# First layer norm applied by one engine instead of two, with renamed expert and lane variables, arena offsets written from named sizes, and shorter event and index expressions in the sort and store code

A Trainium2 kernel in raw Bass, reviewed for correctness before it was run.

## The reference

~~~python
import numpy as np
import jax
import jax.numpy as jnp
def _softmax(x, axis=-1):
    return jax.nn.softmax(x, axis=axis)
def _gelu(x):
    return jax.nn.gelu(x, approximate=True)
def _silu(x):
    return jax.nn.silu(x)
def _sigmoid(x):
    return jax.nn.sigmoid(x)
def _layernorm(x, axis=-1, eps=1e-05):
    m = jnp.mean(x, axis=axis, keepdims=True)
    v = jnp.var(x, axis=axis, keepdims=True)
    return (x - m) / jnp.sqrt(v + eps)
def _scatter_add(tgt, idx, src, axis=0):
    return tgt.at[idx].add(src)
def _segment_sum(src, seg, n):
    return jax.ops.segment_sum(src, seg, n)
kernel_name = 'mk_gnn_ffn_d1_gnn_r8_130099'
def setup_inputs(seed: int=0):
    np.random.seed(seed)
    _w = jnp.asarray
    def _rec_inputs():
        import jax
        import jax.numpy as jnp
        _gk = jax.random.key(seed)
        x = -0.0006008 + 1.001 * jax.random.normal(jax.random.fold_in(_gk, 1), (6250, 256), jnp.float32)
        _s = jax.random.randint(jax.random.fold_in(_gk, 2), (50000,), 0, 6250, jnp.int32)
        _d = jax.random.randint(jax.random.fold_in(_gk, 3), (50000,), 0, 6250, jnp.int32)
        _loop = jnp.arange(6250, dtype=jnp.int32)
        src = jnp.concatenate([_s, _d, _loop])
        dst = jnp.concatenate([_d, _s, _loop])
        _o = jnp.argsort(dst, stable=True)
        src = src[_o]
        dst = dst[_o]
        return (x, src, dst)
    x, src, dst = _rec_inputs()
    def _L0_gnn_setup():
        import jax, jax.numpy as jnp
        import numpy as np
        N_NODES = 1250
        N_EDGES = 20000
        D = 256
        P = 2.0
        key = jax.random.key(seed)
        k1, k2, k3, k4 = jax.random.split(key, 4)
        X = jax.random.normal(k1, (N_NODES, D), dtype=jnp.float32)
        edge_index = jax.random.randint(k2, (2, N_EDGES), 0, N_NODES, dtype=jnp.int64)
        scale = 1.0 / np.sqrt(D)
        W_root = jax.random.normal(k3, (D, D), dtype=jnp.float32) * scale
        W_neigh = jax.random.normal(k4, (D, D), dtype=jnp.float32) * scale
        b = jnp.zeros((D,), dtype=jnp.float32)
        return {'X': X, 'edge_index': edge_index, 'W_root': W_root, 'W_neigh': W_neigh, 'b': b}
    _L0_gnn_all = _L0_gnn_setup()
    _L0_gnn_in = {k: v for k, v in _L0_gnn_all.items() if k in ('W_root', 'W_neigh', 'b')}
    del _L0_gnn_all
    def _L0_ffn_setup():
        import jax, jax.numpy as jnp
        import numpy as np
        E, D, H, TOP_K = (6, 256, 256, 2)
        ROUTER_H = D // 2
        key = jax.random.key(seed)
        ks = jax.random.split(key, 12)
        s = 1.0 / np.sqrt(D)
        sh = 1.0 / np.sqrt(H)
        sr = 1.0 / np.sqrt(ROUTER_H)
        return {'features': jax.random.normal(ks[0], (8, 512, D), dtype=jnp.float32), 'router_w1': jax.random.uniform(ks[1], (D, ROUTER_H), jnp.float32, -s, s), 'router_b1': jnp.zeros((ROUTER_H,), jnp.float32), 'router_w2': jax.random.uniform(ks[2], (ROUTER_H, E), jnp.float32, -sr, sr), 'router_b2': jnp.zeros((E,), jnp.float32), 'expert_w1': jax.random.uniform(ks[3], (E, D, H), jnp.float32, -s, s), 'expert_b1': jnp.zeros((E, H), jnp.float32), 'expert_w2': jax.random.uniform(ks[4], (E, H, H), jnp.float32, -sh, sh), 'expert_b2': jnp.zeros((E, H), jnp.float32), 'expert_w3': jax.random.uniform(ks[5], (E, H, D), jnp.float32, -sh, sh), 'expert_b3': jnp.zeros((E, D), jnp.float32)}
    _L0_ffn_all = _L0_ffn_setup()
    _L0_ffn_in = {k: v for k, v in _L0_ffn_all.items() if k in ('router_w1', 'router_b1', 'router_w2', 'router_b2', 'expert_w1', 'expert_b1', 'expert_w2', 'expert_b2', 'expert_w3', 'expert_b3')}
    del _L0_ffn_all
    return {'x': x, 'src': src, 'dst': dst, 'L0_gnn_W_root': _L0_gnn_in['W_root'], 'L0_gnn_W_neigh': _L0_gnn_in['W_neigh'], 'L0_gnn_b': _L0_gnn_in['b'], 'L0_ffn_router_w1': _L0_ffn_in['router_w1'], 'L0_ffn_router_b1': _L0_ffn_in['router_b1'], 'L0_ffn_router_w2': _L0_ffn_in['router_w2'], 'L0_ffn_router_b2': _L0_ffn_in['router_b2'], 'L0_ffn_expert_w1': _L0_ffn_in['expert_w1'], 'L0_ffn_expert_b1': _L0_ffn_in['expert_b1'], 'L0_ffn_expert_w2': _L0_ffn_in['expert_w2'], 'L0_ffn_expert_b2': _L0_ffn_in['expert_b2'], 'L0_ffn_expert_w3': _L0_ffn_in['expert_w3'], 'L0_ffn_expert_b3': _L0_ffn_in['expert_b3']}
def reference(x, src, dst, L0_gnn_W_root, L0_gnn_W_neigh, L0_gnn_b, L0_ffn_router_w1, L0_ffn_router_b1, L0_ffn_router_w2, L0_ffn_router_b2, L0_ffn_expert_w1, L0_ffn_expert_b1, L0_ffn_expert_w2, L0_ffn_expert_b2, L0_ffn_expert_w3, L0_ffn_expert_b3):
    import jax
    import jax.numpy as jnp
    def _L0_gnn_ref(X, edge_index, W_root, W_neigh, b):
        import jax, jax.numpy as jnp
        import numpy as np
        N_NODES = 1250
        N_EDGES = 20000
        D = 256
        P = 2.0
        n = X.shape[0]
        row, col = (edge_index[0], edge_index[1])
        ones = jnp.ones((row.shape[0],), dtype=X.dtype)
        deg = jax.ops.segment_sum(ones, row, num_segments=n)
        denom = jnp.maximum(deg, 1.0)[:, None]
        neigh_sum = jax.ops.segment_sum(X[col], row, num_segments=n)
        neigh_mean = neigh_sum / denom
        H = jax.nn.relu(X @ W_root + neigh_mean @ W_neigh + b)
        diffs = jnp.abs(H[row] - H[col]) ** P
        gg = jax.ops.segment_sum(diffs, row, num_segments=n) / denom
        return jnp.tanh(gg)
    def _L0_ffn_ref(features, router_w1, router_b1, router_w2, router_b2, expert_w1, expert_b1, expert_w2, expert_b2, expert_w3, expert_b3):
        import jax, jax.numpy as jnp
        import numpy as np
        E, D, H, TOP_K = (6, 256, 256, 2)
        ROUTER_H = D // 2
        rh = jax.nn.relu(features @ router_w1 + router_b1)
        expert_logits = jax.nn.softmax(rh @ router_w2 + router_b2, axis=-1)
        top_w, top_i = jax.lax.top_k(expert_logits, TOP_K)
        routing_weights = jax.nn.softmax(top_w, axis=-1)
        h1 = jax.nn.relu(jnp.einsum('bsd,edh->bseh', features, expert_w1) + expert_b1)
        h2 = jax.nn.relu(jnp.einsum('bseh,ehf->bsef', h1, expert_w2) + expert_b2)
        expert_out = jnp.einsum('bsef,efo->bseo', h2, expert_w3) + expert_b3
        sel = jnp.take_along_axis(expert_out, top_i[:, :, :, None], axis=2)
        combined = jnp.sum(sel * routing_weights[..., None], axis=2)
        return combined
    edge_index = jnp.stack([src, dst])
    x = x + _L0_gnn_ref(_layernorm(x, axis=-1), edge_index, L0_gnn_W_root, L0_gnn_W_neigh, L0_gnn_b)
    x = x + _L0_ffn_ref(_layernorm(x, axis=-1)[None], L0_ffn_router_w1, L0_ffn_router_b1, L0_ffn_router_w2, L0_ffn_router_b2, L0_ffn_expert_w1, L0_ffn_expert_b1, L0_ffn_expert_w2, L0_ffn_expert_b2, L0_ffn_expert_w3, L0_ffn_expert_b3)[0]
    return x
_drawn_inputs = setup_inputs
def setup_inputs(seed=0):
    import zlib
    import numpy as np
    out = dict(_drawn_inputs(seed))
    spreads = {'L0_gnn_b': (0.0, 0.1),
     'L0_ffn_router_b1': (0.0, 0.1),
     'L0_ffn_router_b2': (0.0, 0.1),
     'L0_ffn_expert_b1': (0.0, 0.767),
     'L0_ffn_expert_b2': (0.0, 0.325),
     'L0_ffn_expert_b3': (0.0, 0.1)}
    factors = {}
    for name, (base, spread) in spreads.items():
        noise = np.random.default_rng([zlib.crc32(name.encode()), seed]).standard_normal(out[name].shape)
        drawn = base * np.exp(spread * noise) if base else spread * noise
        out[name] = jnp.asarray(drawn.astype(out[name].dtype))
    for name, factor in factors.items():
        out[name] = (out[name] * factor).astype(out[name].dtype)
    return out
~~~

## The kernel before

This version passed the check below.

Parts that the change does not touch are left out, as marked.

~~~python
from contextlib import ExitStack
import concourse.bass as bass
from concourse import mybir
F32 = mybir.dt.float32
F16 = mybir.dt.float16
I32 = mybir.dt.int32
U32 = mybir.dt.uint32
ALU = mybir.AluOpType
ACT = mybir.ActivationFunctionType
AX_X = mybir.AxisListType.X
P = 128
EPS = 1e-5
SQUARES = 6
HOTS = 6
BANKS = 4
LAG = 3
TOP_PAD = 8
GROUP = 4
class Lane:
    def __init__(self, sem):
        self.sem, self.value = sem, 0
    def add(self, by):
        self.value += by
        return (self, self.value)
class Queue:
    def __init__(self, lane):
        self.steps, self.lane, self.seen = [], lane, {}
    def put(self, issue, after=(), lane=None, by=1):
# ... lines 29 to 35 left out
        return lane.add(by)
    def dma(self, lane, out, in_, after=()):
        return self.put(lambda e: e.dma_start(out, in_), after, lane, 16)
    def prepare(self, issue, after=()):
# ... lines 40 to 50 left out
def gnn_moe_kernel(nc, x, src, dst, w_root, w_neigh, b_gnn, rw1, rb1, rw2, rb2,
                   ew1, eb1, ew2, eb2, ew3, eb3, out):
    N, D = x.shape
    E = src.shape[0]
    NE, _, HID = ew1.shape
    RH = rw1.shape[1]
    KD = D // P
    KH = HID // P
    NB = -(-N // P)
    LAST = N - (NB - 1) * P
    FULL, TAIL = divmod(E, P)
    T = FULL + (TAIL > 0)
    C = 8
    TC = -(-T // C)
    TW = C * TC
    R8 = 8
    RT = P // R8
    GG = -(-((TC * P + NB * (R8 - 1)) // R8) // P)
    HI = GG * R8
    NT = ((E + C * NB * (R8 - 1)) // R8 + NB * (RT - 1)) // RT
    NTR = -(-NT // R8) * R8
    SPARE_ROW = NTR * RT
    TJ = -(-NT // P)
    W1 = D + 2
    W2 = 2 * D
    CODE = 256
    HALF = 1024
    with ExitStack() as ctx:
        def sb(name, shape, dt=F32):
            return ctx.enter_context(nc.sbuf_tensor(name, shape, dt))
        def lane(name):
            return Lane(ctx.enter_context(nc.semaphore(name)))
        xn_table = nc.dram_tensor("xn_table", [NB * P, D], F32, kind="Internal").ap()
        h_table = nc.dram_tensor("h_table", [NB * P, D], F32, kind="Internal").ap()
        edge_list = nc.dram_tensor("edge_list", [SPARE_ROW + C * GG * P, R8], F32, kind="Internal").ap()
        block_of = nc.dram_tensor("block_of", [1, P * TJ], I32, kind="Internal").ap()
# ... lines 87 to 90 left out
        SLOTS = 24
        arena = sb("arena", [P, SLOTS * W1 + 2 * D])
        BT = 8
# ... lines 94 to 111 left out
        HR = 3
        hot_h = [take(TW // 2).bitcast(F16) for _ in range(HR)]
        shifted = [take(TW) for _ in range(2)] + [arena[:, (4 + i) * TW:(5 + i) * TW] for i in range(3)]
        SR = len(shifted)
# ... lines 116 to 149 left out
        ps = [ctx.enter_context(nc.psum_tensor(f"ps{i}", [P, 512], F32)) for i in range(8)]
# ... lines 151 to 261 left out
        v = dve.put(lambda e: e.tensor_scalar(low3, slot_i, R8 - 1, None, ALU.bitwise_and))
        v = dve.put(lambda e: e.tensor_scalar(slot_i, slot_i, 10, 3, ALU.logical_shift_right,
                                              ALU.logical_shift_left), after=[v])
        dve.put(lambda e: e.tensor_copy(lane_of, lane_i), after=[v])
# ... lines 266 to 268 left out
        for c in range(1, C):
            v = dve.put(lambda e, c=c: e.tensor_tensor(before[:, c, :], before[:, c - 1, :], nrow[:, c - 1, :],
                                                       ALU.add), after=[v])
        v = dve.put(lambda e: e.tensor_tensor(rows_b, before[:, C - 1, :], nrow[:, C - 1, :], ALU.add), after=[v])
        v = dve.put(lambda e: e.tensor_scalar(small_i[:, 0, :], rows_b, float(RT - 1), None, ALU.add), after=[v])
        v = dve.put(lambda e: e.tensor_scalar(small_i[:, 1, :], small_i[:, 0, :], 4, None, ALU.logical_shift_right),
                    after=[v])
        v = dve.put(lambda e: e.tensor_copy(nt_f, small_i[:, 1, :]), after=[v])
        v_end = dve.put(lambda e: e.tensor_tensor_scan(end_f, nt_f, nt_f, 0.0, ALU.add, ALU.bypass), after=[v])
        v = dve.put(lambda e: e.tensor_tensor(start_f, end_f, nt_f, ALU.subtract), after=[v_end])
        v = dve.put(lambda e: e.tensor_scalar(start_f, start_f, float(RT), None, ALU.mult), after=[v])
        v = dve.put(lambda e: e.tensor_tensor(move, before, start_f.unsqueeze(1).to_broadcast([P, C, NB]), ALU.add),
                    after=[v])
        v_mv = dve.put(lambda e: e.tensor_tensor(move, move, row0, ALU.subtract), after=[v, v_r0])
        dve.put(lambda e: e.tensor_copy(row_at[:, :, 0:NB], row0))
        dve.put(lambda e: e.tensor_tensor(row_at[:, :, NB:NB + 1], row0[:, :, NB - 1:NB], nrow[:, :, NB - 1:NB], ALU.add))
        v = dve.put(lambda e: e.tensor_copy(jump[:, :, 0:1], move[:, :, 0:1]), after=[v_mv])
        v = dve.put(lambda e: e.tensor_tensor(jump[:, :, 1:NB], move[:, :, 1:NB], move[:, :, 0:NB - 1], ALU.subtract),
                    after=[v])
        for c in range(C):
            v_plan = dve.put(lambda e, c=c: e.tensor_scalar(
                jump[:, c, NB:NB + 1], move[:, c, NB - 1:NB], -1.0, float(SPARE_ROW + c * GG * P),
                ALU.mult, ALU.add), after=[v])
        at = 0
        def carve(n):
            nonlocal at
            at += n
            return big[:, at - n:at]
        lists = carve(C * HI).rearrange("p (c h) -> p c h", c=C)
        lowpart = carve(2 * HI).rearrange("p (c h) -> p c h", c=2)
# ... lines 299 to 302 left out
        code_f = carve(TW)
        is_col_b = carve(BT * HI // 2).bitcast(F16).rearrange("p (m t) -> p m t", t=BT)
        sorting_end = at
        cleared = {}
        def clear_piece(c):
# ... lines 308 to 337 left out
        BY_ACT = 6
        v_code = dve.put(lambda e: e.tensor_copy(code_f, high), after=[v_col, t_place[NB - 1]])
        clear_piece(0)
        for k in range(TW // BT):
            c, t = divmod(k, TC // BT)
            cols, r = slice(k * BT, (k + 1) * BT), k % 2
            old = [t_sort[k - 2]] if k >= 2 else []
            def across(a, m, cols=cols):
                return a[:, cols].unsqueeze(1).to_broadcast([P, m, BT])
            is_col = (is_col_a, is_col_b)[r]
            v_c = dve.put(lambda e, a=across(col_of, HI), is_col=is_col: e.tensor_tensor(
# ... lines 349 to 352 left out
            for u in range(BY_ACT):
                a_ = act.put(lambda e, r=r, u=u, cols=cols, is_col=is_col: e.activation(
                    hot_col[:, r, 0, :, u], is_col[:, :, u], ACT.Copy,
                    scale=code_f[:, cols.start + u:cols.start + u + 1]), after=[v_c, v_code] + old)
            made.append(a_)
            for i, part, u in ((0, high, BY_ACT), (1, low, 0)):
                made.append(dve.put(lambda e, r=r, i=i, u=u, a=across(part, HI), is_col=is_col: e.tensor_tensor(
                    hot_col[:, r, i, :, u:BT], is_col[:, :, u:BT], a[:, :, u:BT], ALU.mult), after=[v_c] + old))
            col_read[k] = made[1:]
            for u in range(BT):
                t_sort[k] = pe.put(lambda e, c=c, r=r, u=u, first=(t == 0 and u == 0), last=(t == TC // BT - 1 and u == BT - 1):
                                   e.matmul(ps[4 + c % 2][:, 0:2 * HI], hot_lane[:, r, :, u],
                                            hot_col[:, r, :, :, u].rearrange("p a m -> p (a m)"), start=first, stop=last),
                                   after=made + ([v_list[c - 2]] if c >= 2 else []))
            if t == 1 and c:
                send_chunk(c - 1)
            if k == 2:
                for c_ in range(C):
                    v_dest[c_] = list_rows_of(c_)
                z_node = dve.put(lambda e: e.memset(node[:, NB - 1, :], 0.0), after=[v_dest[C - 1]])
                l_x = lane("l_x")
                sp.dma(l_x, node[:, 0:NB - 1, :], x[0:(NB - 1) * P, :].rearrange("(b p) d -> p b d", p=P),
                       after=[z_node, t_place[NB - 1]])
                got_x = sp.dma(l_x, node[0:LAST, NB - 1, :], x[(NB - 1) * P:N, :])
        send_chunk(C - 1)
        v_place = v_list[C - 1]
        assert TJ * NB <= 4 * D
        seen = tmp[:, :, :].rearrange("p a n -> p (a n)")[:, 0:TJ * NB].rearrange("p (j b) -> p j b", b=NB)
        v = dve.put(lambda e: e.tensor_tensor(seen, end_f.unsqueeze(1).to_broadcast([P, TJ, NB]),
                                              seg_k[:, :].unsqueeze(2).to_broadcast([P, TJ, NB]), ALU.is_le),
                    after=[v_end, c_segk])
        v = dve.put(lambda e: e.tensor_reduce(seg[:, :], seen, AX_X, ALU.add), after=[v])
        v = dve.put(lambda e: e.tensor_scalar(seg[:, :], seg[:, :], float(NB - 1), None, ALU.min), after=[v])
        v_seg = dve.put(lambda e: e.tensor_scalar(seg_i[:, :], seg[:, :], float(W2), None, ALU.mult), after=[v])
        l_seg = lane("l_seg")
        seg_out = sp.dma(l_seg, block_of.rearrange("a (p j) -> p (a j)", p=P), seg_i[:, :], after=[v_seg])
        got_offs = sp.dma(l_seg, offs[:, :], block_of, after=[seg_out])
        def layer_norm_steps(stat_events, b0=0, n=NB):
            var, root, quot = (nsc[:, i, b0:b0 + n] for i in range(3))
            v0 = dve.put(lambda e: e.tensor_scalar(var, mv[:, b0:b0 + n, 1], EPS, None, ALU.add), after=stat_events)
            a0 = act.put(lambda e: e.activation(root, var, ACT.Sqrt), after=[v0])
            yield a0
            v1 = dve.put(lambda e: e.reciprocal(quot, root), after=[a0])
            v1 = dve.put(lambda e: e.tensor_tensor(quot, quot, var, ALU.mult), after=[v1])
            v1 = dve.put(lambda e: e.tensor_tensor(root, root, quot, ALU.add), after=[v1])
            v1 = dve.put(lambda e: e.tensor_scalar(root, root, 0.5, None, ALU.mult), after=[v1])
            yield dve.put(lambda e: e.reciprocal(rstd[:, b0:b0 + n], root), after=[v1])
        stat = [dve.put(lambda e, b=b: e.bn_stats(stats[:, b, :], node[:, b, :]), after=[got_x]) for b in range(NB)]
        v = [dve.put(lambda e, b=b: e.bn_aggr(mv[:, b, :], stats[:, b, :]), after=[stat[b]]) for b in range(NB)]
        _, v_rstd = layer_norm_steps(v)
        shift1 = nsc[:, 0, :]
        v_shift1 = dve.put(lambda e: e.scalar_tensor_tensor(shift1, mv[:, :, 0], -1.0, rstd[:, :], ALU.mult, ALU.mult),
                           after=[v_rstd])
        l_tab = lane("l_tab")
        CH = 7
        xn_at = {}
        def root_product(b):
            for j in range(KD):
                pe.put(lambda e, b=b, j=j: e.matmul(ps[6 + b % 2][:, 0:D], lhs[:, b % 2, j * P:(j + 1) * P],
                                                    wg[:, j, :], start=(j == 0), stop=False),
                       after=[moved[b], got_wg] + ([r_at[b - 2]] if b >= 2 else []))
            prod[b] = pe.put(lambda e, b=b: e.matmul(ps[6 + b % 2][:, 0:D], ones[0:1, :], bg[:, :],
                                                     start=False, stop=True))
            r_at[b] = act.put(lambda e, b=b: e.activation(node[:, b, :], ps[6 + b % 2][:, 0:D], ACT.Copy),
                              after=[prod[b], xn_written])
        for b in range(NB):
            if b % 2:
                xn_at[b] = act.put(lambda e, b=b: e.activation(
                    node[:, b, :], node[:, b, :], ACT.Identity, bias=shift1[:, b:b + 1], scale=rstd[:, b:b + 1]),
                    after=[v_shift1])
            else:
                xn_at[b] = dve.put(lambda e, b=b: e.tensor_scalar(
                    node[:, b, :], node[:, b, :], mv[:, b, 0:1], rstd[:, b:b + 1], ALU.subtract, ALU.mult),
                    after=[v_rstd])
            if b % CH == CH - 1 or b == NB - 1:
                b0 = b - b % CH
                xn_written = sp.dma(l_tab, xn_table[b0 * P:(b + 1) * P, :].rearrange("(b p) d -> p b d", p=P),
                                    node[:, b0:b + 1, :], after=[xn_at[b], xn_at[b - 1]])
        turned, moved, prod, r_at = {}, {}, {}, {}
        def root_block(b):
            if b < NB:
                for j in range(KD):
                    turned[b] = pe.put(lambda e, j=j: e.transpose(ps[4 + b % 2][:, j * P:(j + 1) * P],
                                                                  node[:, b, j * P:(j + 1) * P], ident[:, :]),
                                       after=[xn_at[b], c_id] + ([moved[b - 2]] if b >= 2 else []))
                moved[b] = act.put(lambda e: e.activation(lhs[:, b % 2, 0:D], ps[4 + b % 2][:, 0:D], ACT.Copy),
                                   after=[turned[b]] + ([prod[b - 2]] if b >= 2 else []))
            if b:
# ... lines 441 to 443 left out
        tiles_of = edge_list[0:NT * RT, :].rearrange("(k u) e -> k (u e)", u=RT)
        listed = sp.dma(l_list, loaded_tiles[:, 0:whole, :],
                        tiles_of[0:whole * P, :].rearrange("(j p) q -> p j q", p=P), after=[scattered, v_dest[C - 1]])
        if rest:
            listed = sp.dma(l_list, loaded_tiles[0:rest, whole, :], tiles_of[whole * P:NT, :])
        per = 512 // P
        for j in range(TJ):
            n = min(P, NT - j * P)
            t_list = pe.put(lambda e, j=j, n=n: e.transpose(
                ps[j // per][:, (j % per) * P:(j % per) * P + n], loaded_tiles[0:n, j, :], ident[0:n, 0:n]),
                after=[listed, v_place])
# ... lines 455 to 463 left out
        l_row = [lane(f"l_row{i}") for i in range(SLOTS)]
        def edge_pass(table, table_written, width, first, cleared, square, beside=None):
            ring = SLOTS - SQUARES if square else SLOTS
            hot_at, got, squared, summed, added, place_of = {}, {}, {}, {}, {}, {}
# ... lines 468 to 517 left out
        HD = 3
# ... lines 519 to 561 left out
        XT = tile0[-1]
        CB, CT = max(len(c) for c in chunks), max(tiles_in)
        assert CT <= P
        W12 = KD * HID + KH * HID + 2 * KH
        REC = W12 + KH * D + D
        at = 0
        def carve(*shape, dt=F32):
            nonlocal at
            n = 1
# ... lines 571 to 583 left out
        NBR = 2 * NE * KH + 1
        bias_rows = carve(P)[0:NBR, :]
        row_b2 = carve(NE)[0:1, :]
        bias_cols = carve(NBR)
        br1 = bias_cols[:, 2 * NE * KH:NBR]
        xn = [carve(GROUP, D) for _ in range(2)]
        xnT = [carve(GROUP, KD, P) for _ in range(2)]
        rh = carve(GROUP * P)
        logits = carve(NB, TOP_PAD)
        gate = carve(2, NB)
        y_row = carve(2, NB, dt=U32)
        shift = carve(NB)
        lane_no = carve(1)
        routed = -(-at // W2)
        tok = carve(XT, dt=U32)
        rec_at = carve(XT, dt=I32)
        top, top_i, pick = (carve(CB, TOP_PAD) for _ in range(3))
        scal = carve(6, CB)
        chosen = carve(2, CB)
        picked = carve(2, NE * CB)
        member, total, cumul, place = (carve(NE * CB) for _ in range(4))
        spot, lane_f, tile_f = (carve(2, CB) for _ in range(3))
        spot_i, part_i = (carve(2 * CB, dt=I32) for _ in range(2))
        ex = carve(8, NE)
        ex_i = carve(NE, dt=I32)
        tile_hot = carve(CB * CT).bitcast(F16)
        past = carve(CT, NE - 1)
        sorting = -(-at // W2)
        row_b3 = carve(NE * D)[0:1, :]
        record_clear = [-(-(at + (ex_ + 1) * REC) // W2) for ex_ in range(NE)]
        records = carve(NE, REC)
        records_flat = records.rearrange("p a b -> p (a b)")
        loaded = -(-at // W2)
        xT = carve(2, KD * P)
        h1, h2 = carve(KH * P), carve(KH * P)
        YB, YG, XR = 3, 6, 4
        y_out = carve(YB, D)
        y_in = carve(YG, D)
        assert at <= NB * W2
        wbuf = arena[:, 0:2 * W12].rearrange("p (r w) -> p r w", r=2)
        xg = arena[:, 2 * W12:2 * W12 + XR * D].rearrange("p (r d) -> p r d", r=XR)
        lane_hot = arena[:, 4 * 4 * D:4 * 4 * D + CB * P // 2].bitcast(F16).rearrange("p (b m) -> p b m", b=CB)
        assert 4 * 4 * D + CB * P <= SLOTS * W1 + 2 * D and 2 * W12 + XR * D <= 4 * 4 * D
        xn_at, xn_out, turned2, moved2, rh_at, log_ps, log_at, xnT_read = ({} for _ in range(8))
        sorted_at, gate_at, ready = {}, {}, {}
        l_xn = [lane("l_xn0"), lane("l_xn1")]
        l_ew = lane("l_ew")
        l_rw = lane("l_rw")
        def load_router():
            clear = [x1_at[routed]]
            sp.dma(l_rw, r1, rw1.rearrange("(k p) n -> p k n", p=P), after=clear)
            sp.dma(l_rw, r2, rw2)
            sp.dma(l_rw, bias_rows[0:NE * KH, :], eb1.rearrange("e (k p) -> (e k) p", p=P))
            sp.dma(l_rw, bias_rows[NE * KH:2 * NE * KH, :], eb2.rearrange("e (k p) -> (e k) p", p=P))
            sp.dma(l_rw, bias_rows[2 * NE * KH:NBR, :], rb1.rearrange("(a n) -> a n", a=1))
            ready["rw"] = sp.dma(l_rw, row_b2, rb2.rearrange("(a n) -> a n", a=1))
            t = pe.put(lambda e: e.transpose(ps[5][:, 0:NBR], bias_rows, ident[0:NBR, 0:NBR]),
                       after=[ready["rw"], sums2])
            ready["bias"] = act.put(lambda e: e.activation(bias_cols, ps[5][:, 0:NBR], ACT.Copy), after=[t])
            ready["pad"] = dve.put(lambda e: e.memset(logits, -1e30), after=clear)
            ready["token"] = pool.put(lambda e: e.iota(lane_no, [[0, 1]], base=0, channel_multiplier=1,
                                                       allow_small_or_imprecise_dtypes=True), after=clear)
        def load_expert(ex_):
            if ex_ == 0:
                sp.dma(l_ew, row_b3, eb3.rearrange("(a e) n -> a (e n)", a=1), after=[x1_at[record_clear[0]]])
            for at_, a in ((0, ew1), (KD * HID, ew2), (W12, ew3)):
                ready["ew"] = sp.dma(l_ew, records[:, ex_, at_:at_ + KH * D].rearrange("p (k n) -> p k n", k=KH),
                                     a[ex_].rearrange("(k p) n -> p k n", p=P), after=[x1_at[record_clear[ex_]]])
        def spread_biases():
            b3_at = {}
            clear = [x1_at[loaded]]
            assert loaded < NB - 5
            for i in range(2):
                a = act.put(lambda e, i=i: e.activation(
                    records[:, :, W12 - 2 * KH + i * KH:W12 - KH + i * KH],
                    bias_cols[:, i * NE * KH:(i + 1) * NE * KH].rearrange("p (e k) -> p e k", e=NE), ACT.Copy),
                    after=clear + [ready["bias"]])
            for ex_ in range(NE):
                t = pe.put(lambda e, ex_=ex_: e.matmul(ps[ex_ % 2][:, 0:D], ones[0:1, :],
                                                       row_b3[:, ex_ * D:(ex_ + 1) * D], start=True, stop=True),
                           after=[ready["ew"], sums2] + ([b3_at[ex_ - 2]] if ex_ >= 2 else []))
                b3_at[ex_] = act.put(lambda e, ex_=ex_: e.activation(
                    records[:, ex_, W12 + KH * D:REC], ps[ex_ % 2][:, 0:D], ACT.Copy), after=[t])
            ready["records"] = b3_at[NE - 1]
        scale_at = {}
        def route(g, done):
            blocks = groups[g]
            b0, n = blocks[0], len(blocks)
            if g not in scale_at:
                z = max(h for h in range(g, len(groups)) if groups[h][-1] <= done)
                span = groups[z][-1] + 1 - b0
                scale_at.update((h, None) for h in range(g, z + 1))
                for b in range(b0, b0 + span):
                    v = dve.put(lambda e, b=b: e.bn_aggr(mv[:, b, :], stats[:, b, :]), after=[stat[b]])
                rest = layer_norm_steps([v], b0, span)
                next(rest)
                yield
                v = next(rest)
                v = dve.put(lambda e: e.scalar_tensor_tensor(
                    shift[:, b0:b0 + span], mv[:, b0:b0 + span, 0], -1.0, rstd[:, b0:b0 + span], ALU.mult, ALU.mult),
                    after=[v])
                scale_at.update((h, v) for h in range(g, z + 1))
# ... lines 686 to 727 left out
        def sort_chunk(s):
# ... lines 729 to 760 left out
            for c in range(2):
                v_is = dve.put(lambda e, c=c: e.tensor_tensor(
                    is_[c], iota[:, 0:NE].unsqueeze(2).to_broadcast(by_expert),
                    chosen[:, c, 0:n].unsqueeze(1).to_broadcast(by_expert), ALU.is_equal), after=[v])
            v_m = dve.put(lambda e: e.tensor_tensor(mem, is_[0], is_[1], ALU.add), after=[v_is])
            t_b = pe.put(lambda e: e.matmul(ps[7][:, 0:NE * n], below[:, :], member[:, 0:NE * n],
                                            start=True, stop=True), after=[v_m, sums2] + was)
            t_a = pe.put(lambda e: e.matmul(ps[7][:, 256:256 + NE * n], ones[:, :], member[:, 0:NE * n],
                                            start=True, stop=True))
            yield
            v = dve.put(lambda e: e.tensor_scalar(s_w1, s_w2, 1.0, None, ALU.add), after=[a])
            v = dve.put(lambda e: e.reciprocal(gate[:, 0, b0:b0 + n], s_w1), after=[v])
            gate_at[s] = dve.put(lambda e: e.tensor_tensor(gate[:, 1, b0:b0 + n], s_w2, gate[:, 0, b0:b0 + n],
                                                           ALU.mult), after=[v])
            v = dve.put(lambda e: e.tensor_copy(total[:, 0:NE * n], ps[7][:, 256:256 + NE * n]), after=[t_a])
            v = dve.put(lambda e: e.tensor_tensor_scan(cumul[:, 0:NE * n], total[:, 0:NE * n], total[:, 0:NE * n],
                                                       0.0, ALU.add, ALU.bypass), after=[v])
            prev, own, tiles, upto_t, first_t, off = (ex[:, i, :] for i in range(6))
            yield
            v = dve.put(lambda e: e.memset(prev[:, 0:1], 0.0), after=[v])
            v = dve.put(lambda e: e.tensor_copy(prev[:, 1:NE], cum[:, 0:NE - 1, n - 1]), after=[v])
            v = dve.put(lambda e: e.tensor_tensor(own, cum[:, :, n - 1], prev, ALU.subtract), after=[v])
            v = dve.put(lambda e: e.tensor_scalar(ex_i, own, float(P - 1), None, ALU.add), after=[v])
            v = dve.put(lambda e: e.tensor_scalar(ex_i, ex_i, 7, None, ALU.logical_shift_right), after=[v])
            v = dve.put(lambda e: e.tensor_copy(tiles, ex_i), after=[v])
            v = dve.put(lambda e: e.tensor_tensor_scan(upto_t, tiles, tiles, 0.0, ALU.add, ALU.bypass), after=[v])
            v = dve.put(lambda e: e.tensor_tensor(first_t, upto_t, tiles, ALU.subtract), after=[v])
            v = dve.put(lambda e: e.scalar_tensor_tensor(off, first_t, float(P), prev, ALU.mult, ALU.subtract),
                        after=[v])
            yield
            v = dve.put(lambda e: e.tensor_tensor(plc, cum, tot, ALU.subtract), after=[v])
            v = dve.put(lambda e: e.tensor_tensor(plc, plc, off.unsqueeze(2).to_broadcast(by_expert), ALU.add),
                        after=[v])
            v = dve.put(lambda e: e.tensor_tensor(place[:, 0:NE * n], place[:, 0:NE * n], ps[7][:, 0:NE * n],
                                                  ALU.add), after=[v, t_b])
            for c in range(2):
                v_p = dve.put(lambda e, c=c: e.tensor_tensor(is_[c], is_[c], plc, ALU.mult), after=[v])
            for c in range(2):
                v = dve.put(lambda e, c=c: e.tensor_reduce(spot[:, c, 0:n], is_[c].rearrange("p a b -> p b a"),
                                                           AX_X, ALU.add), after=[v_p])
            spots = spot_i.rearrange("p (c b) -> p c b", c=2)[:, :, 0:n]
            parts = part_i.rearrange("p (c b) -> p c b", c=2)[:, :, 0:n]
            v = dve.put(lambda e: e.tensor_copy(y_row[:, :, b0:b0 + n], spot[:, :, 0:n]), after=[v])
            yield
            v = dve.put(lambda e: e.tensor_copy(spots, spot[:, :, 0:n]), after=[v])
            v = dve.put(lambda e: e.tensor_scalar(parts, spots, P - 1, None, ALU.bitwise_and), after=[v])
            v = dve.put(lambda e: e.tensor_copy(lane_f[:, :, 0:n], parts), after=[v])
            v = dve.put(lambda e: e.tensor_scalar(parts, spots, 7, None, ALU.logical_shift_right), after=[v])
            v = dve.put(lambda e: e.tensor_copy(tile_f[:, :, 0:n], parts), after=[v])
            v = dve.put(lambda e: e.tensor_tensor(
                past[:, 0:nt, :], iota[:, 0:nt].unsqueeze(2).to_broadcast([P, nt, NE - 1]),
                upto_t[:, 0:NE - 1].unsqueeze(1).to_broadcast([P, nt, NE - 1]), ALU.is_ge), after=[v])
            v = dve.put(lambda e: e.tensor_reduce(cumul[:, 0:nt], past[:, 0:nt, :], AX_X, ALU.add), after=[v])
            v = ready["rec", s] = dve.put(lambda e: e.tensor_scalar(
                rec_at[:, tile0[s]:tile0[s] + nt], cumul[:, 0:nt], float(REC), None, ALU.mult), after=[v])
            assert NB <= 2048 and NE * CB <= 256
            th = tile_hot[:, 0:2 * n * nt].rearrange("p (a b j) -> p a b j", a=2, b=n)
            wide = [P, n, nt]
            hot_read = []
            for c in range(2):
                yield
                v = dve.put(lambda e, c=c: e.tensor_tensor(
                    th[:, 1, :, :], iota[:, 0:nt].unsqueeze(1).to_broadcast(wide),
                    tile_f[:, c, 0:n].unsqueeze(2).to_broadcast(wide), ALU.is_equal), after=[v] + hot_read)
                dve.put(lambda e: e.tensor_scalar(th[:, 0, :, :], th[:, 1, :, :], lane_no, None, ALU.mult),
                        after=[v, ready["token"]])
                v = dve.put(lambda e: e.tensor_tensor(
                    th[:, 1, :, :], th[:, 1, :, :], iota[:, b0:b0 + n].unsqueeze(2).to_broadcast(wide), ALU.mult),
                    after=[dve.lane.add(0)])
                yield
                v = dve.put(lambda e, c=c: e.tensor_tensor(
                    lane_hot[:, 0:n, :], iota[:, :].unsqueeze(1).to_broadcast([P, n, P]),
                    lane_f[:, c, 0:n].unsqueeze(2).to_broadcast([P, n, P]), ALU.is_equal), after=[v, sums2])
                for i in range(n):
                    t = pe.put(lambda e, c=c, i=i: e.matmul(
                        ps[7][:, 0:2 * nt].rearrange("p (a j) -> p a j", a=2), lane_hot[:, i, :], th[:, :, i, :],
                        start=(c == 0 and i == 0), stop=(c == 1 and i == n - 1)), after=[v])
                hot_read = [t]
            yield
            v = dve.put(lambda e: e.tensor_copy(cumul[:, 0:nt], ps[7][:, 0:nt]), after=[t])
            sorted_at[s] = dve.put(lambda e: e.scalar_tensor_tensor(
                tok[:, tile0[s]:tile0[s] + nt], ps[7][:, nt:2 * nt], float(P), cumul[:, 0:nt], ALU.mult, ALU.add),
                after=[v])
        sq = acc.rearrange("p (b w) -> p b w", w=W2)
        XG = 4
        l_xr = [lane("l_xr0"), lane("l_xr1")]
        xr = arena[:, 0:2 * XG * D].rearrange("p (h r d) -> p h r d", h=2, r=XG)
        XD = 8
        mid = arena[:, 2 * XG * D:2 * XG * D + XD * D].rearrange("p (r d) -> p r d", d=D)
        x1_at, tanh_at, prod_at, got_xr, stat = {}, {}, {}, {}, {}
        v_half = dve.put(lambda e: e.tensor_scalar(deg[:, :], deg[:, :], 0.5, None, ALU.mult), after=[sums2, v_rden])
        def reload_x(g):
            b, nb = g * XG, min(XG, NB - g * XG)
            full = min(nb, NB - 1 - b)
            free = [x1_at[b - XG - 1]] if g >= 2 else [sums2]
            if full:
                got_xr[g] = sp.dma(l_xr[g % 2], xr[:, g % 2, 0:full, :],
                                   x[b * P:(b + full) * P, :].rearrange("(b p) d -> p b d", p=P), after=free)
            if full < nb:
                zr = pool.put(lambda e: e.memset(xr[:, g % 2, full, :], 0.0), after=free)
                got_xr[g] = sp.dma(l_xr[g % 2], xr[0:LAST, g % 2, full, :], x[(NB - 1) * P:N, :], after=[zr])
        def half_products(b):
            t1 = mid[:, b % XD, :]
            v = dve.put(lambda e: e.scalar_tensor_tensor(t1, node[:, b, :], deg[:, b:b + 1], sq[:, b, 0:D],
                                                         ALU.mult, ALU.subtract),
                        after=[v_half, h_at[NB - 1]] + ([x1_at[b - XD]] if b >= XD else []))
            prod_at[b] = pool.put(lambda e: e.tensor_tensor(t1, t1, node[:, b, :], ALU.mult), after=[v])
        def finish_x1(b):
            t1 = mid[:, b % XD, :]
            v = dve.put(lambda e: e.scalar_tensor_tensor(t1, t1, 2.0, sq[:, b, D:W2], ALU.mult, ALU.add),
                        after=[prod_at[b]])
            tanh_at[b] = act.put(lambda e: e.activation(t1, t1, ACT.Tanh, scale=rden[:, b:b + 1]), after=[v])
# ... lines 873 to 900 left out
        SKEW = 2
# ... lines 902 to 921 left out
        y_table = [nc.dram_tensor(f"y_table{s}", [c * P, D], F32, kind="Internal").ap() for s, c in enumerate(tiles_in)]
# ... lines 923 to 953 left out
        def layer(k, bank, left_at, moving, free, out_h, out_free, bias_at):
# ... lines 955 to 960 left out
            for m in range(KH):
                a = act.put(lambda e, m=m: e.activation(
                    out_h[:, m * P:(m + 1) * P], ps[bank][:, m * P:(m + 1) * P], ACT.Relu,
                    bias=wbuf[:, k % 2, bias_at + m:bias_at + m + 1]), after=[t] + out_free)
            return t, a
        def layer1(k):
            t1_at[k], h1_at[k] = layer(
                k, 1, 0, xT[:, k % 2, :], [moved[k], copied[k]] + ([h1_at[k - 1]] if k else []),
                h1, [t2_at[k - 1]] if k else [done1], W12 - 2 * KH)
        def layer2(k):
            t2_at[k], h2_at[k] = layer(
                k, 2, KD * HID, h1, [h1_at[k]] + ([h2_at[k - 1]] if k else []),
                h2, [t3_at[k - 1]] if k else [done1], W12 - KH)
        def layer3(k):
            pe.prepare(record_of(k, mybir.EngineType.PE, pe_rec), after=[ready["rec", chunk_of[k]]])
            for j in range(KH):
                t3_at[k] = pe.put(lambda e, j=j: e.matmul(
                    ps[3][:, 0:D], h2[:, j * P:(j + 1) * P],
                    records_flat[:, bass.ds(pe_rec[k] + (W12 + j * D), D)], start=(j == 0), stop=(j == KH - 1)),
                    after=[h2_at[k], ready["records"]] + ([y_at[k - 1]] if k else []))
        def finish(k):
            y_at[k] = dve.put(lambda e: e.tensor_tensor(
                y_out[:, k % YB, :], ps[3][:, 0:D], records_flat[:, bass.ds(dve_rec[k] + (W12 + KH * D), D)],
                ALU.add), after=[t3_at[k], done1] + ([y_sent[k - YB]] if k >= YB else []))
            s = chunk_of[k]
            y_sent[k] = sp.dma(l_y[k % YB], y_table[s][(k - tile0[s]) * P:(k - tile0[s] + 1) * P, :], y_out[:, k % YB, :], after=[y_at[k]])
        back, added = {}, {}
        def bring_back(b):
            s = [b in c for c in chunks].index(True)
            for c in range(2):
                i = 2 * b + c
                back[i] = pool.put(lambda e, c=c, i=i: e.indirect_dma_start(
                    out=y_in[:, i % YG, :], out_offset=None, in_=y_table[s],
                    in_offset=bass.IndirectOffsetOnAxis(ap=y_row[:, c, b:b + 1], axis=0)),
                    after=[y_sent[tile0[s + 1] - 1 - j] for j in range(YB)] + [done1]
                    + ([added[i - YG]] if i >= YG else []), lane=l_back[i % YG], by=16)
        def add_back(b):
            nonlocal stored
            for c in range(2):
                i = 2 * b + c
                added[i] = dve.put(lambda e, c=c, i=i: e.scalar_tensor_tensor(
                    node[:, b, :], y_in[:, i % YG, :], gate[:, c, b:b + 1], node[:, b, :], ALU.mult, ALU.add),
                    after=[back[i]] + ([added[i - 1]] if c else []))
            g = b // GROUP
            if b == groups[g][-1]:
                b0 = groups[g][0]
                full = b + 1 if b < NB - 1 else b
                if full > b0:
                    stored = sp.dma(l_out, out[b0 * P:full * P, :].rearrange("(b p) d -> p b d", p=P),
                                    node[:, b0:full, :], after=[added[i]])
# ... lines 1011 to 1013 left out
        AHEAD = 4
# ... lines 1015 to 1070 left out
_INS = ["x", "src", "dst", "L0_gnn_W_root", "L0_gnn_W_neigh", "L0_gnn_b", "L0_ffn_router_w1", "L0_ffn_router_b1",
        "L0_ffn_router_w2", "L0_ffn_router_b2", "L0_ffn_expert_w1", "L0_ffn_expert_b1", "L0_ffn_expert_w2",
        "L0_ffn_expert_b2", "L0_ffn_expert_w3", "L0_ffn_expert_b3"]
def kernel(**inputs):
# ... lines 1075 to 1079 left out
    for name in _INS:
        a = np.ascontiguousarray(inputs[name])
        arrays[f"in_{name}"] = a
        args.append(nc.dram_tensor(f"in_{name}", a.shape, mybir.dt.from_np(a.dtype), kind="ExternalInput").ap())
    args.append(nc.dram_tensor("result", arrays["in_x"].shape, F32, kind="ExternalOutput").ap())
# ... lines 1085 to 1088 left out
~~~

## The change

The revision simplifies the first layer norm by having the Vector engine normalise every node block in place, which removes the separate shift vector and the Scalar engine's half of the work. Each table store then needs to wait only for the last Vector instruction of its group. The rest is tidying: expert loop variables get longer names, the arena offset of `lane_hot` is derived from `XG` and `XD`, and the chunk sort uses the event of the previous instruction instead of a zero increment on the lane.

~~~diff
--- before.py
+++ after.py
@@ -280,9 +280,10 @@
         v = dve.put(lambda e: e.tensor_tensor(move, before, start_f.unsqueeze(1).to_broadcast([P, C, NB]), ALU.add),
                     after=[v])
         v_mv = dve.put(lambda e: e.tensor_tensor(move, move, row0, ALU.subtract), after=[v, v_r0])
         dve.put(lambda e: e.tensor_copy(row_at[:, :, 0:NB], row0))
-        dve.put(lambda e: e.tensor_tensor(row_at[:, :, NB:NB + 1], row0[:, :, NB - 1:NB], nrow[:, :, NB - 1:NB], ALU.add))
+        dve.put(lambda e: e.tensor_tensor(row_at[:, :, NB:NB + 1], row0[:, :, NB - 1:NB], nrow[:, :, NB - 1:NB],
+                                          ALU.add))
         v = dve.put(lambda e: e.tensor_copy(jump[:, :, 0:1], move[:, :, 0:1]), after=[v_mv])
         v = dve.put(lambda e: e.tensor_tensor(jump[:, :, 1:NB], move[:, :, 1:NB], move[:, :, 0:NB - 1], ALU.subtract),
                     after=[v])
         for c in range(C):
@@ -359,9 +360,10 @@
                 made.append(dve.put(lambda e, r=r, i=i, u=u, a=across(part, HI), is_col=is_col: e.tensor_tensor(
                     hot_col[:, r, i, :, u:BT], is_col[:, :, u:BT], a[:, :, u:BT], ALU.mult), after=[v_c] + old))
             col_read[k] = made[1:]
             for u in range(BT):
-                t_sort[k] = pe.put(lambda e, c=c, r=r, u=u, first=(t == 0 and u == 0), last=(t == TC // BT - 1 and u == BT - 1):
+                first, last = t == 0 and u == 0, t == TC // BT - 1 and u == BT - 1
+                t_sort[k] = pe.put(lambda e, c=c, r=r, u=u, first=first, last=last:
                                    e.matmul(ps[4 + c % 2][:, 0:2 * HI], hot_lane[:, r, :, u],
                                             hot_col[:, r, :, :, u].rearrange("p a m -> p (a m)"), start=first, stop=last),
                                    after=made + ([v_list[c - 2]] if c >= 2 else []))
             if t == 1 and c:
@@ -399,11 +401,8 @@
             yield dve.put(lambda e: e.reciprocal(rstd[:, b0:b0 + n], root), after=[v1])
         stat = [dve.put(lambda e, b=b: e.bn_stats(stats[:, b, :], node[:, b, :]), after=[got_x]) for b in range(NB)]
         v = [dve.put(lambda e, b=b: e.bn_aggr(mv[:, b, :], stats[:, b, :]), after=[stat[b]]) for b in range(NB)]
         _, v_rstd = layer_norm_steps(v)
-        shift1 = nsc[:, 0, :]
-        v_shift1 = dve.put(lambda e: e.scalar_tensor_tensor(shift1, mv[:, :, 0], -1.0, rstd[:, :], ALU.mult, ALU.mult),
-                           after=[v_rstd])
         l_tab = lane("l_tab")
         CH = 7
         xn_at = {}
         def root_product(b):
@@ -415,20 +414,14 @@
                                                      start=False, stop=True))
             r_at[b] = act.put(lambda e, b=b: e.activation(node[:, b, :], ps[6 + b % 2][:, 0:D], ACT.Copy),
                               after=[prod[b], xn_written])
         for b in range(NB):
-            if b % 2:
-                xn_at[b] = act.put(lambda e, b=b: e.activation(
-                    node[:, b, :], node[:, b, :], ACT.Identity, bias=shift1[:, b:b + 1], scale=rstd[:, b:b + 1]),
-                    after=[v_shift1])
-            else:
-                xn_at[b] = dve.put(lambda e, b=b: e.tensor_scalar(
-                    node[:, b, :], node[:, b, :], mv[:, b, 0:1], rstd[:, b:b + 1], ALU.subtract, ALU.mult),
-                    after=[v_rstd])
+            xn_at[b] = v_xn = dve.put(lambda e, b=b: e.tensor_scalar(
+                node[:, b, :], node[:, b, :], mv[:, b, 0:1], rstd[:, b:b + 1], ALU.subtract, ALU.mult), after=[v_rstd])
             if b % CH == CH - 1 or b == NB - 1:
                 b0 = b - b % CH
                 xn_written = sp.dma(l_tab, xn_table[b0 * P:(b + 1) * P, :].rearrange("(b p) d -> p b d", p=P),
-                                    node[:, b0:b + 1, :], after=[xn_at[b], xn_at[b - 1]])
+                                    node[:, b0:b + 1, :], after=[v_xn])
         turned, moved, prod, r_at = {}, {}, {}, {}
         def root_block(b):
             if b < NB:
                 for j in range(KD):
@@ -604,14 +597,14 @@
         member, total, cumul, place = (carve(NE * CB) for _ in range(4))
         spot, lane_f, tile_f = (carve(2, CB) for _ in range(3))
         spot_i, part_i = (carve(2 * CB, dt=I32) for _ in range(2))
         ex = carve(8, NE)
-        ex_i = carve(NE, dt=I32)
+        expert_ii = carve(NE, dt=I32)
         tile_hot = carve(CB * CT).bitcast(F16)
         past = carve(CT, NE - 1)
         sorting = -(-at // W2)
         row_b3 = carve(NE * D)[0:1, :]
-        record_clear = [-(-(at + (ex_ + 1) * REC) // W2) for ex_ in range(NE)]
+        record_clear = [-(-(at + (expert_i + 1) * REC) // W2) for expert_i in range(NE)]
         records = carve(NE, REC)
         records_flat = records.rearrange("p a b -> p (a b)")
         loaded = -(-at // W2)
         xT = carve(2, KD * P)
@@ -619,12 +612,14 @@
         YB, YG, XR = 3, 6, 4
         y_out = carve(YB, D)
         y_in = carve(YG, D)
         assert at <= NB * W2
+        XG = 4
+        XD = 8
         wbuf = arena[:, 0:2 * W12].rearrange("p (r w) -> p r w", r=2)
         xg = arena[:, 2 * W12:2 * W12 + XR * D].rearrange("p (r d) -> p r d", r=XR)
-        lane_hot = arena[:, 4 * 4 * D:4 * 4 * D + CB * P // 2].bitcast(F16).rearrange("p (b m) -> p b m", b=CB)
-        assert 4 * 4 * D + CB * P <= SLOTS * W1 + 2 * D and 2 * W12 + XR * D <= 4 * 4 * D
+        lane_hot = arena[:, (2 * XG + XD) * D:(2 * XG + XD) * D + CB * P // 2].bitcast(F16).rearrange("p (b m) -> p b m", b=CB)
+        assert (2 * XG + XD) * D + CB * P // 2 <= SLOTS * W1 + 2 * D and 2 * W12 + XR * D <= (2 * XG + XD) * D
         xn_at, xn_out, turned2, moved2, rh_at, log_ps, log_at, xnT_read = ({} for _ in range(8))
         sorted_at, gate_at, ready = {}, {}, {}
         l_xn = [lane("l_xn0"), lane("l_xn1")]
         l_ew = lane("l_ew")
@@ -640,16 +635,16 @@
             t = pe.put(lambda e: e.transpose(ps[5][:, 0:NBR], bias_rows, ident[0:NBR, 0:NBR]),
                        after=[ready["rw"], sums2])
             ready["bias"] = act.put(lambda e: e.activation(bias_cols, ps[5][:, 0:NBR], ACT.Copy), after=[t])
             ready["pad"] = dve.put(lambda e: e.memset(logits, -1e30), after=clear)
-            ready["token"] = pool.put(lambda e: e.iota(lane_no, [[0, 1]], base=0, channel_multiplier=1,
+            ready["lane"] = pool.put(lambda e: e.iota(lane_no, [[0, 1]], base=0, channel_multiplier=1,
                                                        allow_small_or_imprecise_dtypes=True), after=clear)
-        def load_expert(ex_):
-            if ex_ == 0:
+        def load_expert(expert_i):
+            if expert_i == 0:
                 sp.dma(l_ew, row_b3, eb3.rearrange("(a e) n -> a (e n)", a=1), after=[x1_at[record_clear[0]]])
             for at_, a in ((0, ew1), (KD * HID, ew2), (W12, ew3)):
-                ready["ew"] = sp.dma(l_ew, records[:, ex_, at_:at_ + KH * D].rearrange("p (k n) -> p k n", k=KH),
-                                     a[ex_].rearrange("(k p) n -> p k n", p=P), after=[x1_at[record_clear[ex_]]])
+                ready["ew"] = sp.dma(l_ew, records[:, expert_i, at_:at_ + KH * D].rearrange("p (k n) -> p k n", k=KH),
+                                     a[expert_i].rearrange("(k p) n -> p k n", p=P), after=[x1_at[record_clear[expert_i]]])
         def spread_biases():
             b3_at = {}
             clear = [x1_at[loaded]]
             assert loaded < NB - 5
@@ -657,14 +652,14 @@
                 a = act.put(lambda e, i=i: e.activation(
                     records[:, :, W12 - 2 * KH + i * KH:W12 - KH + i * KH],
                     bias_cols[:, i * NE * KH:(i + 1) * NE * KH].rearrange("p (e k) -> p e k", e=NE), ACT.Copy),
                     after=clear + [ready["bias"]])
-            for ex_ in range(NE):
-                t = pe.put(lambda e, ex_=ex_: e.matmul(ps[ex_ % 2][:, 0:D], ones[0:1, :],
-                                                       row_b3[:, ex_ * D:(ex_ + 1) * D], start=True, stop=True),
-                           after=[ready["ew"], sums2] + ([b3_at[ex_ - 2]] if ex_ >= 2 else []))
-                b3_at[ex_] = act.put(lambda e, ex_=ex_: e.activation(
-                    records[:, ex_, W12 + KH * D:REC], ps[ex_ % 2][:, 0:D], ACT.Copy), after=[t])
+            for expert_i in range(NE):
+                t = pe.put(lambda e, expert_i=expert_i: e.matmul(ps[expert_i % 2][:, 0:D], ones[0:1, :],
+                                                       row_b3[:, expert_i * D:(expert_i + 1) * D], start=True, stop=True),
+                           after=[ready["ew"], sums2] + ([b3_at[expert_i - 2]] if expert_i >= 2 else []))
+                b3_at[expert_i] = act.put(lambda e, expert_i=expert_i: e.activation(
+                    records[:, expert_i, W12 + KH * D:REC], ps[expert_i % 2][:, 0:D], ACT.Copy), after=[t])
             ready["records"] = b3_at[NE - 1]
         scale_at = {}
         def route(g, done):
             blocks = groups[g]
@@ -779,11 +774,11 @@
             yield
             v = dve.put(lambda e: e.memset(prev[:, 0:1], 0.0), after=[v])
             v = dve.put(lambda e: e.tensor_copy(prev[:, 1:NE], cum[:, 0:NE - 1, n - 1]), after=[v])
             v = dve.put(lambda e: e.tensor_tensor(own, cum[:, :, n - 1], prev, ALU.subtract), after=[v])
-            v = dve.put(lambda e: e.tensor_scalar(ex_i, own, float(P - 1), None, ALU.add), after=[v])
-            v = dve.put(lambda e: e.tensor_scalar(ex_i, ex_i, 7, None, ALU.logical_shift_right), after=[v])
-            v = dve.put(lambda e: e.tensor_copy(tiles, ex_i), after=[v])
+            v = dve.put(lambda e: e.tensor_scalar(expert_ii, own, float(P - 1), None, ALU.add), after=[v])
+            v = dve.put(lambda e: e.tensor_scalar(expert_ii, expert_ii, 7, None, ALU.logical_shift_right), after=[v])
+            v = dve.put(lambda e: e.tensor_copy(tiles, expert_ii), after=[v])
             v = dve.put(lambda e: e.tensor_tensor_scan(upto_t, tiles, tiles, 0.0, ALU.add, ALU.bypass), after=[v])
             v = dve.put(lambda e: e.tensor_tensor(first_t, upto_t, tiles, ALU.subtract), after=[v])
             v = dve.put(lambda e: e.scalar_tensor_tensor(off, first_t, float(P), prev, ALU.mult, ALU.subtract),
                         after=[v])
@@ -821,13 +816,13 @@
                 yield
                 v = dve.put(lambda e, c=c: e.tensor_tensor(
                     th[:, 1, :, :], iota[:, 0:nt].unsqueeze(1).to_broadcast(wide),
                     tile_f[:, c, 0:n].unsqueeze(2).to_broadcast(wide), ALU.is_equal), after=[v] + hot_read)
-                dve.put(lambda e: e.tensor_scalar(th[:, 0, :, :], th[:, 1, :, :], lane_no, None, ALU.mult),
-                        after=[v, ready["token"]])
+                v = dve.put(lambda e: e.tensor_scalar(th[:, 0, :, :], th[:, 1, :, :], lane_no, None, ALU.mult),
+                            after=[v, ready["lane"]])
                 v = dve.put(lambda e: e.tensor_tensor(
                     th[:, 1, :, :], th[:, 1, :, :], iota[:, b0:b0 + n].unsqueeze(2).to_broadcast(wide), ALU.mult),
-                    after=[dve.lane.add(0)])
+                    after=[v])
                 yield
                 v = dve.put(lambda e, c=c: e.tensor_tensor(
                     lane_hot[:, 0:n, :], iota[:, :].unsqueeze(1).to_broadcast([P, n, P]),
                     lane_f[:, c, 0:n].unsqueeze(2).to_broadcast([P, n, P]), ALU.is_equal), after=[v, sums2])
@@ -841,12 +836,10 @@
             sorted_at[s] = dve.put(lambda e: e.scalar_tensor_tensor(
                 tok[:, tile0[s]:tile0[s] + nt], ps[7][:, nt:2 * nt], float(P), cumul[:, 0:nt], ALU.mult, ALU.add),
                 after=[v])
         sq = acc.rearrange("p (b w) -> p b w", w=W2)
-        XG = 4
         l_xr = [lane("l_xr0"), lane("l_xr1")]
         xr = arena[:, 0:2 * XG * D].rearrange("p (h r d) -> p h r d", h=2, r=XG)
-        XD = 8
         mid = arena[:, 2 * XG * D:2 * XG * D + XD * D].rearrange("p (r d) -> p r d", d=D)
         x1_at, tanh_at, prod_at, got_xr, stat = {}, {}, {}, {}, {}
         v_half = dve.put(lambda e: e.tensor_scalar(deg[:, :], deg[:, :], 0.5, None, ALU.mult), after=[sums2, v_rden])
         def reload_x(g):
@@ -982,9 +975,10 @@
             y_at[k] = dve.put(lambda e: e.tensor_tensor(
                 y_out[:, k % YB, :], ps[3][:, 0:D], records_flat[:, bass.ds(dve_rec[k] + (W12 + KH * D), D)],
                 ALU.add), after=[t3_at[k], done1] + ([y_sent[k - YB]] if k >= YB else []))
             s = chunk_of[k]
-            y_sent[k] = sp.dma(l_y[k % YB], y_table[s][(k - tile0[s]) * P:(k - tile0[s] + 1) * P, :], y_out[:, k % YB, :], after=[y_at[k]])
+            row = (k - tile0[s]) * P
+            y_sent[k] = sp.dma(l_y[k % YB], y_table[s][row:row + P, :], y_out[:, k % YB, :], after=[y_at[k]])
         back, added = {}, {}
         def bring_back(b):
             s = [b in c for c in chunks].index(True)
             for c in range(2):
~~~

## The check

The check is the build for the chip, then a run in the instruction-level simulator with its race detector on. The run must end, and the outputs must be finite and agree with the reference within bounds. The ways it can end:

A. it passes
B. a data race: two accesses to the same memory (SBUF, PSUM or DRAM) that nothing orders, a PSUM bank conflict among them
C. a semaphore race: a wait that different increments can meet, or an increment or clear that is not ordered with a wait and can change what the wait sees
D. deadlock or hang: instructions wait on each other for ever, whether the build finds the cycle, the simulator stops, or the run times out
E. NaN or inf turns up in an output or on the way
F. wrong values: finite, but they differ from the reference by more than the check allows
G. a read of memory that was never written or still holds another tile's data, or an access out of bounds
H. the build refuses the kernel: no space, an operand or instruction that the hardware rules do not allow, or a check of the builder such as low-precision accumulation
I. the chip stops the program with an error

## The review, before the run

**First layer norm (the only real change in ordering).** `xn_at[b] = v_xn = dve.put(...)` now covers all 49 blocks.
- The operands are those the even blocks already used: `mv[:, b, 0:1]` and `rstd[:, b:b + 1]` with subtract then mult. This is the same value as `rstd*x - mean*rstd` apart from rounding.
- `after=[v_rstd]` is on the Vector lane. It is later than every `bn_stats` read of `node` and every `bn_aggr` write of `mv`, so the in-place write is ordered.

**Table store.** `after=[v_xn]` replaces two events.
- All blocks of a group are now on one lane that counts one per instruction. Reaching the last value therefore requires every earlier increment.
- With `CH = 7` and NB = 49, groups end at b = 6, 13, ..., 48. `v_xn` is always the group's last block, and `b0` is unchanged.

**Lost Scalar-to-SP and Scalar-to-PE order.** This place deserves the least trust. SP and PE used to wait for the Scalar engine through odd `xn_at[b]`, and later accesses could have leaned on that.
- The Vector engine waits for `a0` (the Sqrt) before `v_rstd`. Every `xn_at[b]` therefore follows every Scalar instruction up to `a0`.
- Between `a0` and the removed activations the Scalar engine issued nothing, so SP and PE lose only the removed instructions.

**Lost Vector-to-Scalar order.** The Scalar engine used to wait for `v_shift1`.
- It still waits for `v0` in `layer_norm_steps`, which follows the whole sort and the statistics.
- The Vector instructions between `v0` and `v_shift1` touch only `nsc` and `rstd`. The Scalar engine no longer reads `rstd` here.

**`node` reuse.**
- `turned[b]` waits for `xn_at[b]`.
- `r_at[b]` overwrites `node[:, b, :]` after `[prod[b], xn_written]`. `prod[b]` follows the transposes through `moved[b]`, and the final `xn_written` is the total on `l_tab`. WAR is closed against both PE and DMA.

**PSUM 4 and 5.** `t_list` waits for `v_place`, and `turned` waits for a Vector event past the sort. The sort's last reads are therefore ordered before the transposes. Banks and `start` flags are unchanged.

**`nsc`.** The plane that held `shift1` is now only `var`. The second layer norm's rewrite of it has one reader fewer.

**Sort matmul flags.** `first, last = t == 0 and u == 0, ...` parses as two conditions. Both are bound as lambda defaults, so no late binding occurs. TC = 104 gives 13 groups per chunk, with one start and one stop each.

**`sort_chunk`.**
- `dve.lane.add(0)` returned the lane's current value, which is the value just returned by the put of `th[:, 0]`. Using `v` gives the same wait.
- The overwrite of `th[:, 1]` still follows its read. `lane_hot` then waits for the second multiply.

**Arena.**
- `(2 * XG + XD) * D` is 16·256 = 4096, equal to the old `4 * 4 * D`.
- `lane_hot` takes CB·P/2 fp32 words, so the relaxed assertion states the true size against 24·258 + 512 = 6704.
- 2·W12 + XR·D = 2056 + 1024 = 3080, which is below 4096.
- `XG` and `XD` move earlier with the same values.

**Renames.**
- `expert_i` and `expert_ii` replace `ex_` and `ex_i` consistently in the shown code. The `expert_i=expert_i` default binds in the lambda.
- `ready["lane"]` is set in `load_router` and read in the sort. A leftover `ready["token"]`, `ex_i` or `v_shift1` in the omitted lines would be a Python error at build. Nothing shown suggests one.

**`finish`.** `row` is local and the slice is evaluated before `sp.dma` is called. The y-table rows are identical.

**Numerics and initialisation.** The tail rows of block 48 are zeroed by `z_node`. A zero row gives variance 0 plus `EPS`, so the result stays finite. No new buffer is read.

Chances: A 94%, B 2%, C 0.5%, D 0.5%, E 0.3%, F 1%, G 0.5%, H 1%, I 0.2%.

Forecast: A

## The result

The version passed the check.

## Which parts matter

Each of these was run through the same check:

- the change without its part at lines 284 to 363 (from `dve.put(lambda e: e.tensor_tensor(row_at[:, :, NB:NB + 1], row0[:, :, `) of the kernel before: passed the check

## Why

The version passed. Three places carry the risk.

**The normalised blocks and the table store.** The Vector engine now writes all 49 blocks of `node` (NB = 49).
- Each instruction adds one to a single lane, so one event covers all earlier blocks of a group. The groups end at b = 6, 13, 20, 27, 34, 41 and 48, and `v_xn` is always the group's last block.
- `after=[v_xn]` therefore covers the group's writes, as did the old pair `after=[xn_at[b], xn_at[b - 1]]`, which was needed because two lanes were involved.
- Had the one event been kept while odd blocks stayed on the Scalar engine, the group ending at b = 6 would have left blocks 1, 3 and 5 unordered with the store, a data race (not run).

**Order once carried by the Scalar engine.** Odd blocks used to give PE and SP a Scalar event.
- The Vector engine's `rstd` chain waits for the Sqrt through `after=[a0]`, so each `xn_at[b]` follows all Scalar work up to that point. In the printed code the Scalar engine issues nothing between `a0` and the removed activations.
- On the consumer side, `turned[b]` waits for `xn_at[b]`. `r_at[b]` overwrites the block only after `[prod[b], xn_written]`. `prod[b]` follows `moved[b]` and so the transposes, and `xn_written` covers the stores.
- `xn_written` there keeps the Scalar engine from writing into a block still being stored.

**The chunk sort.** The old `dve.lane.add(0)` gave the lane's current value, which the preceding put had just produced. The new text assigns that put to `v` and waits on it, so the wait value is the same. Without the assignment, `v` would have stayed the compare's event, and the in-place multiply on `th[:, 1]` would have had only program order behind the read of it. Whether the check objects to that is not run.

**The arena.** `(2 * XG + XD) * D` is 16 · 256 = 4096, the old `4 * 4 * D`, and it is exactly where `mid` ends. `lane_hot` holds fp16 in CB·P/2 fp32 words, so the new assertion states its real size; the old one asked for twice that. Writing `(XG + XD) * D` throughout would give 3072, and the assertion on 2056 + 1024 = 3080 would have refused the build (not run).

**Numerics.** Odd blocks now compute `(x - mean) * rstd` where they computed `rstd * x + shift`, so only the rounding differs. The outputs stayed within bounds.

**What the runs settle.** The run without the part at lines 284 to 363 also passed. It restores the one-line `row_at` add and the inline `first` and `last`, so that part is not needed for the pass, as its text suggests. No run isolates the layer norm, the arena or the chunk sort. The pass does show that no omitted line broke the check through a leftover old name. How omitted lines use `xn_written` or `node` is vouched for only by the pass.

## On a chip

The pass says nothing about speed: the Vector engine now does 49 normalising passes where it did 25, and whether that costs time on a chip is not shown. The Trainium skill's VectorE page warns about outputs that partially overlap a single source in the two-port modes; here input and output are the same addresses, which by the code is not a partial overlap, but no chip run is shown.

## The review in hindsight

The forecast was right. The step that decided it was treating the engine swap as a loss of ordering and closing it: Vector events after `v_rstd` already follow the Sqrt `a0`, and the Scalar engine issued nothing between `a0` and the removed activations. The check that one lane makes `after=[v_xn]` cover a whole group was the other half.

One citation is indirect, though not wrong. Under "PSUM 4 and 5" the review cites that `t_list` waits for `v_place`. With NT = 897, TJ is 8 and `per` is 4, so `ps[j // per]` is bank 0 or 1; that line writes neither bank 4 nor bank 5. Its wait bears on them through PE's program order, for transposes issued after it, and the calls of `root_block` are in omitted lines. The direct support in the printed code is `turned[b]` waiting for `xn_at[b]`, which covers Vector work before it and Scalar work up to `a0`.

## What to carry to other kernels

When work moves from two engines to one, list the waits that used the removed engine's events and check that the remaining event still follows everything those waits covered. Where one event stands for a group, check that every member increments the same in-order lane, that the event is the total of all increments on the members' lane (as the final `xn_written` is on `l_tab`), or that the instruction raising the event has waited for the others; the Trainium skill's architecture page says engines run in parallel and synchronise only through semaphores. When a literal offset becomes an expression, put the numbers in and compare it with the end of the neighbouring region.
